# Start-up schedule: placement of the bottom-MLP blocks and weight splits among the first tiles' turns and dots, and the sync queue's order of weight loads and pair moves

A Trainium2 kernel in raw Bass, reviewed for correctness before it was run.

## The reference

~~~python
import numpy as np
import jax
import jax.numpy as jnp
def _softmax(x, axis=-1):
    return jax.nn.softmax(x, axis=axis)
def _gelu(x):
    return jax.nn.gelu(x, approximate=True)
def _silu(x):
    return jax.nn.silu(x)
def _sigmoid(x):
    return jax.nn.sigmoid(x)
def _layernorm(x, axis=-1, eps=1e-05):
    m = jnp.mean(x, axis=axis, keepdims=True)
    v = jnp.var(x, axis=axis, keepdims=True)
    return (x - m) / jnp.sqrt(v + eps)
def _scatter_add(tgt, idx, src, axis=0):
    return tgt.at[idx].add(src)
def _segment_sum(src, seg, n):
    return jax.ops.segment_sum(src, seg, n)
kernel_name = 'mk_rec_standalone_d1_rec_r8_65707b'
def setup_inputs(seed: int=0):
    np.random.seed(seed)
    _w = jnp.asarray
    def _rec_inputs():
        import jax
        import jax.numpy as jnp
        _rk = jax.random.key(seed)
        r_numerical_input = -0.00338568 + 1.0005 * jax.random.normal(jax.random.fold_in(_rk, 1), (1024, 13), jnp.float32)
        r_categorical_inputs = jnp.stack([jax.random.randint(jax.random.fold_in(jax.random.fold_in(_rk, 2), 0), (1024,), 2, 12500, jnp.int32), jax.random.randint(jax.random.fold_in(jax.random.fold_in(_rk, 2), 1), (1024,), 1, 99999, jnp.int32), jax.random.randint(jax.random.fold_in(jax.random.fold_in(_rk, 2), 2), (1024,), 0, 12500, jnp.int32), jax.random.randint(jax.random.fold_in(jax.random.fold_in(_rk, 2), 3), (1024,), 5, 12500, jnp.int32), jax.random.randint(jax.random.fold_in(jax.random.fold_in(_rk, 2), 4), (1024,), 20, 99993, jnp.int32), jax.random.randint(jax.random.fold_in(jax.random.fold_in(_rk, 2), 5), (1024,), 0, 99993, jnp.int32), jax.random.randint(jax.random.fold_in(jax.random.fold_in(_rk, 2), 6), (1024,), 2, 99999, jnp.int32), jax.random.randint(jax.random.fold_in(jax.random.fold_in(_rk, 2), 7), (1024,), 2, 99995, jnp.int32), jax.random.randint(jax.random.fold_in(jax.random.fold_in(_rk, 2), 8), (1024,), 0, 99999, jnp.int32), jax.random.randint(jax.random.fold_in(jax.random.fold_in(_rk, 2), 9), (1024,), 2, 99986, jnp.int32), jax.random.randint(jax.random.fold_in(jax.random.fold_in(_rk, 2), 10), (1024,), 4, 99999, jnp.int32), jax.random.randint(jax.random.fold_in(jax.random.fold_in(_rk, 2), 11), (1024,), 15, 99999, jnp.int32), jax.random.randint(jax.random.fold_in(jax.random.fold_in(_rk, 2), 12), (1024,), 0, 99989, jnp.int32), jax.random.randint(jax.random.fold_in(jax.random.fold_in(_rk, 2), 13), (1024,), 5, 99990, jnp.int32), jax.random.randint(jax.random.fold_in(jax.random.fold_in(_rk, 2), 14), (1024,), 2, 99996, jnp.int32), jax.random.randint(jax.random.fold_in(jax.random.fold_in(_rk, 2), 15), (1024,), 3, 99994, jnp.int32), jax.random.randint(jax.random.fold_in(jax.random.fold_in(_rk, 2), 16), (1024,), 0, 99998, jnp.int32), jax.random.randint(jax.random.fold_in(jax.random.fold_in(_rk, 2), 17), (1024,), 13, 99998, jnp.int32), jax.random.randint(jax.random.fold_in(jax.random.fold_in(_rk, 2), 18), (1024,), 10, 12498, jnp.int32), jax.random.randint(jax.random.fold_in(jax.random.fold_in(_rk, 2), 19), (1024,), 0, 99999, jnp.int32), jax.random.randint(jax.random.fold_in(jax.random.fold_in(_rk, 2), 20), (1024,), 0, 99995, jnp.int32), jax.random.randint(jax.random.fold_in(jax.random.fold_in(_rk, 2), 21), (1024,), 1, 99998, jnp.int32), jax.random.randint(jax.random.fold_in(jax.random.fold_in(_rk, 2), 22), (1024,), 1, 99997, jnp.int32), jax.random.randint(jax.random.fold_in(jax.random.fold_in(_rk, 2), 23), (1024,), 2, 99989, jnp.int32), jax.random.randint(jax.random.fold_in(jax.random.fold_in(_rk, 2), 24), (1024,), 6, 12500, jnp.int32), jax.random.randint(jax.random.fold_in(jax.random.fold_in(_rk, 2), 25), (1024,), 2, 99995, jnp.int32)], axis=1)
        return (r_numerical_input, r_categorical_inputs)
    r_numerical_input, r_categorical_inputs = _rec_inputs()
    def _L0_rec_setup():
        import jax, jax.numpy as jnp
        import numpy as np
        B = 2048
        NUM_DENSE = 13
        NUM_TABLES = 26
        VOCAB = 12500
        D = 128
        BOT = [512, 256, 128]
        TOP = [1024, 1024, 512, 256, 1]
        TOP_IN = 27 * 26 // 2 + D + 1
        def _linear_params(key, fan_in, fan_out):
            kw, kb = jax.random.split(key)
            w = jax.random.normal(kw, (fan_out, fan_in), jnp.float32) * np.sqrt(2.0 / (fan_in + fan_out))
            b = jax.random.normal(kb, (fan_out,), jnp.float32) * np.sqrt(1.0 / fan_out)
            return (w, b)
        def _dlrm_forward(numerical_input, categorical_inputs, emb_tables, bot_params, top_params):
            x = numerical_input
            for w, b in bot_params:
                x = jax.nn.relu(x @ w.T + b)
            bottom = x
            emb = jax.vmap(lambda tbl, idx: tbl[idx])(emb_tables, categorical_inputs.T)
            concat = jnp.concatenate([bottom[:, None, :], jnp.transpose(emb, (1, 0, 2))], axis=1)
            inter = jnp.einsum('bnd,bmd->bnm', concat, concat)
            ti, tj = jnp.tril_indices(NUM_TABLES + 1, -1)
            inter_flat = inter[:, ti, tj]
            pad = jnp.zeros((numerical_input.shape[0], 1), dtype=bottom.dtype)
            y = jnp.concatenate([bottom, inter_flat, pad], axis=1)
            for w, b in top_params[:-1]:
                y = jax.nn.relu(y @ w.T + b)
            w, b = top_params[-1]
            return y @ w.T + b
        key = jax.random.key(seed)
        ks = jax.random.split(key, 16)
        numerical_input = jax.random.normal(ks[0], (B, NUM_DENSE), jnp.float32)
        categorical_inputs = jax.random.randint(ks[1], (B, NUM_TABLES), 0, VOCAB, jnp.int64 if jax.config.jax_enable_x64 else jnp.int32)
        bound = np.sqrt(1.0 / VOCAB)
        emb_tables = jax.random.uniform(ks[2], (NUM_TABLES, VOCAB, D), jnp.float32, -bound, bound)
        bw0, bb0 = _linear_params(ks[3], NUM_DENSE, BOT[0])
        bw1, bb1 = _linear_params(ks[4], BOT[0], BOT[1])
        bw2, bb2 = _linear_params(ks[5], BOT[1], BOT[2])
        tw0, tb0 = _linear_params(ks[6], TOP_IN, TOP[0])
        tw0 = tw0.at[:, -1].set(0.0)
        tw1, tb1 = _linear_params(ks[7], TOP[0], TOP[1])
        tw2, tb2 = _linear_params(ks[8], TOP[1], TOP[2])
        tw3, tb3 = _linear_params(ks[9], TOP[2], TOP[3])
        tw4, tb4 = _linear_params(ks[10], TOP[3], TOP[4])
        return dict(numerical_input=numerical_input, categorical_inputs=categorical_inputs, emb_tables=emb_tables, bw0=bw0, bb0=bb0, bw1=bw1, bb1=bb1, bw2=bw2, bb2=bb2, tw0=tw0, tb0=tb0, tw1=tw1, tb1=tb1, tw2=tw2, tb2=tb2, tw3=tw3, tb3=tb3, tw4=tw4, tb4=tb4)
    _L0_rec_all = _L0_rec_setup()
    _L0_rec_in = {k: v for k, v in _L0_rec_all.items() if k in ('emb_tables', 'bw0', 'bb0', 'bw1', 'bb1', 'bw2', 'bb2', 'tw0', 'tb0', 'tw1', 'tb1', 'tw2', 'tb2', 'tw3', 'tb3', 'tw4', 'tb4')}
    del _L0_rec_all
    return {'r_numerical_input': r_numerical_input, 'r_categorical_inputs': r_categorical_inputs, 'L0_rec_emb_tables': _L0_rec_in['emb_tables'], 'L0_rec_bw0': _L0_rec_in['bw0'], 'L0_rec_bb0': _L0_rec_in['bb0'], 'L0_rec_bw1': _L0_rec_in['bw1'], 'L0_rec_bb1': _L0_rec_in['bb1'], 'L0_rec_bw2': _L0_rec_in['bw2'], 'L0_rec_bb2': _L0_rec_in['bb2'], 'L0_rec_tw0': _L0_rec_in['tw0'], 'L0_rec_tb0': _L0_rec_in['tb0'], 'L0_rec_tw1': _L0_rec_in['tw1'], 'L0_rec_tb1': _L0_rec_in['tb1'], 'L0_rec_tw2': _L0_rec_in['tw2'], 'L0_rec_tb2': _L0_rec_in['tb2'], 'L0_rec_tw3': _L0_rec_in['tw3'], 'L0_rec_tb3': _L0_rec_in['tb3'], 'L0_rec_tw4': _L0_rec_in['tw4'], 'L0_rec_tb4': _L0_rec_in['tb4']}
def reference(r_numerical_input, r_categorical_inputs, L0_rec_emb_tables, L0_rec_bw0, L0_rec_bb0, L0_rec_bw1, L0_rec_bb1, L0_rec_bw2, L0_rec_bb2, L0_rec_tw0, L0_rec_tb0, L0_rec_tw1, L0_rec_tb1, L0_rec_tw2, L0_rec_tb2, L0_rec_tw3, L0_rec_tb3, L0_rec_tw4, L0_rec_tb4):
    import jax
    import jax.numpy as jnp
    def _L0_rec_ref(numerical_input, categorical_inputs, emb_tables, bw0, bb0, bw1, bb1, bw2, bb2, tw0, tb0, tw1, tb1, tw2, tb2, tw3, tb3, tw4, tb4):
        import jax, jax.numpy as jnp
        import numpy as np
        B = 2048
        NUM_DENSE = 13
        NUM_TABLES = 26
        VOCAB = 12500
        D = 128
        BOT = [512, 256, 128]
        TOP = [1024, 1024, 512, 256, 1]
        TOP_IN = 27 * 26 // 2 + D + 1
        def _linear_params(key, fan_in, fan_out):
            kw, kb = jax.random.split(key)
            w = jax.random.normal(kw, (fan_out, fan_in), jnp.float32) * np.sqrt(2.0 / (fan_in + fan_out))
            b = jax.random.normal(kb, (fan_out,), jnp.float32) * np.sqrt(1.0 / fan_out)
            return (w, b)
        def _dlrm_forward(numerical_input, categorical_inputs, emb_tables, bot_params, top_params):
            x = numerical_input
            for w, b in bot_params:
                x = jax.nn.relu(x @ w.T + b)
            bottom = x
            emb = jax.vmap(lambda tbl, idx: tbl[idx])(emb_tables, categorical_inputs.T)
            concat = jnp.concatenate([bottom[:, None, :], jnp.transpose(emb, (1, 0, 2))], axis=1)
            inter = jnp.einsum('bnd,bmd->bnm', concat, concat)
            ti, tj = jnp.tril_indices(NUM_TABLES + 1, -1)
            inter_flat = inter[:, ti, tj]
            pad = jnp.zeros((numerical_input.shape[0], 1), dtype=bottom.dtype)
            y = jnp.concatenate([bottom, inter_flat, pad], axis=1)
            for w, b in top_params[:-1]:
                y = jax.nn.relu(y @ w.T + b)
            w, b = top_params[-1]
            return y @ w.T + b
        bot = [(bw0, bb0), (bw1, bb1), (bw2, bb2)]
        top = [(tw0, tb0), (tw1, tb1), (tw2, tb2), (tw3, tb3), (tw4, tb4)]
        return _dlrm_forward(numerical_input, categorical_inputs, emb_tables, bot, top)
    y = _L0_rec_ref(r_numerical_input, r_categorical_inputs, L0_rec_emb_tables, L0_rec_bw0, L0_rec_bb0, L0_rec_bw1, L0_rec_bb1, L0_rec_bw2, L0_rec_bb2, L0_rec_tw0, L0_rec_tb0, L0_rec_tw1, L0_rec_tb1, L0_rec_tw2, L0_rec_tb2, L0_rec_tw3, L0_rec_tb3, L0_rec_tw4, L0_rec_tb4)
    return y
_drawn_inputs = setup_inputs
def setup_inputs(seed=0):
    import zlib
    import numpy as np
    out = dict(_drawn_inputs(seed))
    spreads = {}
    factors = {}
    for name, (base, spread) in spreads.items():
        noise = np.random.default_rng([zlib.crc32(name.encode()), seed]).standard_normal(out[name].shape)
        drawn = base * np.exp(spread * noise) if base else spread * noise
        out[name] = jnp.asarray(drawn.astype(out[name].dtype))
    for name, factor in factors.items():
        out[name] = (out[name] * factor).astype(out[name].dtype)
    return out
~~~

## The kernel before

This version passed the check below.

~~~python
from contextlib import ExitStack
import concourse.bass as bass
import concourse.mybir as mybir
F32 = mybir.dt.float32
F32R = mybir.dt.float32r
I32 = mybir.dt.int32
ALU = mybir.AluOpType
ACT = mybir.ActivationFunctionType
P = 128
B = 1024
TILES = B // P
GROUPS = TILES // 2
N = 2 * P
DENSE = 13
TABLES = 26
D = 128
BOT = (512, 256, 128)
TOP = (1024, 1024, 512, 256)
PAIRS = TABLES * (TABLES + 1) // 2
TOP_IN = D + PAIRS + 1
HALF = TABLES // 2
TURNS = (4, 3, 3, 3)
TURN0 = tuple(sum(TURNS[:q]) for q in range(4))
NT = 2 * len(TURNS)
SLOT = 32
QUAD = 4
QROWS = P // QUAD
SPANS = 4
SPAN = QROWS // SPANS
PER_BANK = 4
SMALL = 14
SMALL_HALF = SMALL // 2
def big_column(c, r):
    return 18 - r + 4 * c
def small_place():
    place = []
    for c in range(3):
        for r in range(4):
            j, at = 11 + r - 4 * c, 32 * r + big_column(c, r)
            place.append((j, c, at))
            if c == 2 and r < 2:
                place.append((2 - r, c, at + j))
    return place
SMALL_PLACE = small_place()
KCH = (4, 8, 8, 4)
STAGE = 1024
STAGES = 3
W_OFF = [sum(KCH[m] * TOP[m] for m in range(n)) for n in range(4)]
W_COLS = W_OFF[3] + KCH[3] * TOP[3]
LOADS = W_COLS // STAGE
BOT_BLOCKS = [(n, m) for n in range(3) for m in range(BOT[n] // P)]
TOP_BLOCKS = [(n, m) for n in range(4) for m in range(TOP[n] // P)]
HID = len(TOP_BLOCKS) - TOP[3] // P
NB = len(TOP_BLOCKS) + 1
BOT_PARTS = GROUPS
BOT_N = B // BOT_PARTS
BOT_NB = len(BOT_BLOCKS) * BOT_PARTS
PART0 = [0, 8, 16]
VECS = (4, 2, 1, 8, 8, 4, 2, 2)
V_BOT = (0, 4, 6)
V_TOP = (7, 15, 23, 27)
V_LAST = 29
def tile_units(d):
    return [("turn", d, c) for c in range(NT)] + [("dots", d, s) for s in range(SPANS)]
LEAD = 4
UNTIL = 0.65
def group_order(next_units, lead_units):
    cost = [KCH[n] for n, _ in TOP_BLOCKS]
    order = []
    done = 0
    placed = [0, 0]
    for i, c in enumerate(cost):
        order.append(("block", i))
        done += c / sum(cost)
        for n, (units, share) in enumerate(((next_units, done / UNTIL),
                                            (lead_units, (done - UNTIL) / (1 - UNTIL)))):
            due = max(0, min(len(units), int(len(units) * share + 1e-6)))
            order += units[placed[n]:due]
            placed[n] = max(due, placed[n])
        if i == HID - 1:
            order.append(("split",))
    return order + [("last",)]
PAIR_UNITS = tile_units(0) + tile_units(1)
ORDER = group_order(PAIR_UNITS[LEAD:], [("turn", 2, c) for c in range(LEAD)])
NEXT_LAST_ORDER = group_order(PAIR_UNITS[LEAD:], [])
LAST_ORDER = [("block", i) for i in range(len(TOP_BLOCKS))] + [("last",)]
def start_order():
    units = tile_units(0) + tile_units(1) + [("turn", 2, c) for c in range(LEAD)]
    blocks = [4, 2, 5, 1, 1, 5, 1, 2] + [0] * 8 + [4, 1, 2]
    order, w, b = [], 0, 0
    while units or w < LOADS:
        for _ in range(blocks.pop(0) if blocks else 0):
            order.append(("bottom", *divmod(b, len(BOT_BLOCKS))))
            b += 1
            if b > 3 and w < LOADS:
                order.append(("weights", w))
                w += 1
        if units:
            order.append(units.pop(0))
        if w < LOADS and b > 7:
            order.append(("weights", w))
            w += 1
    assert b == BOT_PARTS * len(BOT_BLOCKS)
    return order + [("split",)]
START_ORDER = start_order()
def build(nc, xT, idx, tables, bw0, bw1, bw2, w0, w1, w2, w3, vecs, last_bias, out):
    with ExitStack() as ctx:
        def sb(name, shape, dt, stack=ctx):
            return stack.enter_context(nc.sbuf_tensor(name, shape, dt))
        def sem(name):
            return ctx.enter_context(nc.semaphore(name))
        w_hi = sb("w_hi", [P, W_COLS], F32R)
        w_lo = sb("w_lo", [P, W_COLS], F32R)
        bottom = sb("bottom", [P, B], F32)
        ident = sb("ident", [P, P], F32)
        vec = sb("vec", [P, sum(VECS)], F32)
        bias4 = sb("bias4", [P, 1], F32)
        rows_of = sb("rows_of", [P, TILES * TABLES], I32)
        rows_now = sb("rows_now", [P, 2, TABLES], I32)
        gathered = sb("gathered", [P, HALF, D], F32)
        vT = sb("vT", [P, QROWS, QUAD, SLOT], F32)
        pairs = sb("pairs", [P, 3, 2, P], F32)
        relu = sb("relu", [P, 2, N], F32)
        y = sb("y", [P, TILES], F32)
        dots_j = sb("dots_j", [32 + SMALL_HALF, SMALL_HALF, P], F32)
        with ExitStack() as first:
            idx_raw = sb("idx_raw", [P, TILES * TABLES], I32, first)
            idx_wrap = sb("idx_wrap", [P, TILES * TABLES], I32, first)
            x_in = sb("x_in", [DENSE, B], F32, first)
            bw0_sb = sb("bw0_sb", [DENSE, BOT[0]], F32, first)
            bw1_sb = sb("bw1_sb", [P, BOT[0] // P, BOT[1]], F32, first)
            bw2_sb = sb("bw2_sb", [P, BOT[1] // P, BOT[2]], F32, first)
            hb0 = sb("hb0", [P, BOT[0] // P, BOT_N], F32, first)
            hb1 = sb("hb1", [P, BOT[1] // P, BOT_N], F32, first)
            stage = sb("stage", [P, STAGES, STAGE], F32, first)
        h_a = sb("h_a", [P, 8, 2, N], F32R)
        h_b = sb("h_b", [P, 8, 2, N], F32R)
        acc = ctx.enter_context(nc.psum_tensor("acc", [P, 2, 512], F32))
        turned = ctx.enter_context(nc.psum_tensor("turned", [P, 2, 512], F32))
        dots = ctx.enter_context(nc.psum_tensor("dots", [P, 2, 2, 512], F32))
        small_in = sem("small_in")
        idx_in = sem("idx_in")
        stage_in = [sem(f"stage_in{s}") for s in range(STAGES)]
        w_hi_done = sem("w_hi_done")
        w_lo_done = sem("w_lo_done")
        ident_zero = sem("ident_zero")
        ident_done = sem("ident_done")
        base_done = sem("base_done")
        idx_steps = sem("idx_steps")
        rows_copied = sem("rows_copied")
        rows_in = [sem(f"rows_in{q}") for q in range(len(TURNS))]
        part_free = sem("part_free")
        turn_done = sem("turn_done")
        vT_act = sem("vT_act")
        vT_dve = sem("vT_dve")
        vT_pads = sem("vT_pads")
        vT_bottom = sem("vT_bottom")
        span_done = sem("span_done")
        span_act = sem("span_act")
        span_dve = sem("span_dve")
        pairs_zero = sem("pairs_zero")
        pairs_in = sem("pairs_in")
        x_hi_done = sem("x_hi_done")
        x_lo_done = sem("x_lo_done")
        block_done = sem("block_done")
        block_read = sem("block_read")
        part_done = sem("part_done")
        y_out = sem("y_out")
        def w_part(w, n, k, m):
            at = W_OFF[n] + k * TOP[n] + m * P
            return w[:, at:at + P]
        def rows_of_group(g):
            return bass.ds(g * N, N)
        def layer_in(n):
            return (h_b, h_a, h_b, h_a)[n]
        def out_of(n):
            return (h_a, h_b, h_a)[n]
        block = ctx.enter_context(nc.Block())
        @block.sync
        def _(sp):
            sp.dma_start(idx_raw[:], idx).then_inc(idx_in, 16)
            sp.dma_start(x_in[:], xT).then_inc(small_in, 16)
            sp.dma_start(bw0_sb[:], bw0).then_inc(small_in, 16)
            sp.dma_start(vec[:], vecs).then_inc(small_in, 16)
            sp.dma_start(bw1_sb[:], bw1.rearrange("(k p) o -> p k o", p=P)).then_inc(small_in, 16)
            sp.dma_start(bw2_sb[:], bw2.rearrange("(k p) o -> p k o", p=P)).then_inc(small_in, 16)
            sp.dma_start(bias4[:], last_bias.to_broadcast([P, 1])).then_inc(small_in, 16)
            def load_weights(n):
                s = n % STAGES
                if n >= STAGES:
                    sp.wait_ge(w_lo_done, n - STAGES + 1)
                layer = max(m for m in range(4) if W_OFF[m] <= n * STAGE)
                src = (w0, w1, w2, w3)[layer]
                chunks = STAGE // TOP[layer]
                k = (n * STAGE - W_OFF[layer]) // TOP[layer]
                sp.dma_start(stage[:, s, :].rearrange("p (k o) -> p k o", k=chunks),
                             src[k * P:(k + chunks) * P, :].rearrange("(k p) o -> p k o", p=P)
                             ).then_inc(stage_in[s], 16)
            def move_pairs(t, d):
                sp.wait_ge(span_act, SPANS * (t + 1))
                sp.wait_ge(span_dve, SPANS * (t + 1))
                for j, c, at in SMALL_PLACE:
                    lower = j <= SMALL_HALF
                    sp.dma_start(pairs[at:at + j, c, d, :],
                                 dots_j[32 * lower:32 * lower + j, (j - 1) % SMALL_HALF, :]
                                 ).then_inc(pairs_in, 16)
            for n in range(LOADS):
                load_weights(n)
            with sp.Fori(0, GROUPS) as g:
                for d in range(2):
                    move_pairs(2 * g + d, d)
            sp.wait_ge(block_read, BOT_NB + NB * GROUPS)
            sp.dma_start(out.rearrange("(p t) o -> p (t o)", p=P), y[:]).then_inc(y_out, 16)
            sp.wait_ge(y_out, 16)
        @block.gpsimd
        def _(pool):
            nc.gpsimd.iota(rows_of[:], [[0, TILES], [tables.shape[0] // TABLES, TABLES]],
                           base=0, channel_multiplier=0).then_inc(base_done, 1)
            nc.gpsimd.memset(ident[:], 0.0).then_inc(ident_zero, 1)
            pool.wait_ge(ident_zero, 1)
            nc.gpsimd.affine_select(out=ident[:], in_=ident[:], compare_op=ALU.not_equal, fill=1.0, base=0,
                                    pattern=[[-1, P]], channel_multiplier=1).then_inc(ident_done, 1)
            def take_rows(t, d):
                nc.gpsimd.tensor_copy(rows_now[:, d, :], rows_of[:, bass.ds(t * TABLES, TABLES)]
                                      ).then_inc(rows_copied, 1)
            def gather(t, d, half, first_use=False):
                for q, n in enumerate(TURNS):
                    if not first_use:
                        pool.wait_ge(turn_done, NT * t + 4 * half + q - 3)
                        pool.sem_inc(part_free, 1)
                    for e in range(TURN0[q], TURN0[q] + n):
                        c = HALF * half + e
                        nc.gpsimd.indirect_dma_start(
                            gathered[:, e, :], None, tables,
                            bass.IndirectOffsetOnAxis(ap=rows_now[:, d, c:c + 1], axis=0)
                        ).then_inc(rows_in[q], 16)
            pool.wait_ge(idx_steps, 4)
            take_rows(0, 0)
            take_rows(1, 1)
            pool.wait_ge(rows_copied, 2)
            gather(0, 0, 0, first_use=True)
            gather(0, 0, 1)
            for half in range(2):
                gather(1, 1, half)
            with pool.Fori(1, TILES // 2) as k:
                for q, n in enumerate(TURNS):
                    pool.wait_ge(rows_in[q], 16 * n * 2 * 2 * k)
                for d in range(2):
                    take_rows(2 * k + d, d)
                pool.wait_ge(rows_copied, 2 * (k + 1))
                for d in range(2):
                    for half in range(2):
                        gather(2 * k + d, d, half)
        @block.tensor
        def _(pe):
            def products(out_ap, terms, done):
                for n, (lhsT, rhs) in enumerate(terms):
                    last = nc.tensor.matmul(out_ap, lhsT, rhs, start=(n == 0), stop=(n == len(terms) - 1))
                last.then_inc(done, 1)
            def bottom_block(h, i):
                n, m = BOT_BLOCKS[i]
                b = len(BOT_BLOCKS) * h + i
                if b >= 2:
                    pe.wait_ge(block_read, b - 1)
                if m == 0 and b > 0:
                    pe.wait_ge(block_read, b)
                o = slice(m * P, (m + 1) * P)
                if n == 0:
                    terms = [(bw0_sb[:, o], x_in[:, h * BOT_N:(h + 1) * BOT_N])]
                elif n == 1:
                    terms = [(bw1_sb[:, k, o], hb0[:, k, :]) for k in range(BOT[0] // P)]
                else:
                    terms = [(bw2_sb[:, k, o], hb1[:, k, :]) for k in range(BOT[1] // P)]
                products(acc[:, b % 2, 0:BOT_N], terms, block_done)
            def turn(t, c, first_use=False):
                q, half = c % 4, c // 4
                pe.wait_ge(rows_in[q], 16 * TURNS[q] * (2 * t + half + 1))
                if not first_use:
                    pe.wait_ge(vT_act if c % 2 else vT_dve, 4 * t + c // 2)
                for e in range(TURNS[q]):
                    last = nc.tensor.transpose(turned[:, c % 2, e * P:(e + 1) * P],
                                               gathered[:, TURN0[q] + e, :], ident[:])
                last.then_inc(turn_done, 1)
            def span(t, s, first_use=False):
                if s == 0:
                    pe.wait_ge(vT_act, 4 * (t + 1))
                    pe.wait_ge(vT_dve, 4 * (t + 1))
                    pe.wait_ge(vT_bottom, t + 1)
                if not first_use:
                    pe.wait_ge(span_act, SPANS * t + s - 1)
                    pe.wait_ge(span_dve, SPANS * t + s - 1)
                for e in range(SPAN):
                    a = SPAN * s + e
                    at = (e % PER_BANK) * QUAD * TABLES
                    last = nc.tensor.matmul(dots[:, s % 2, e // PER_BANK, at:at + QUAD * TABLES],
                                            vT[:, a].rearrange("p q n -> p (q n)"), vT[:, a, :, 1:TABLES + 1],
                                            start=True, stop=True)
                last.then_inc(span_done, 1)
            def top_block(g, i):
                n, m = TOP_BLOCKS[i]
                pe.wait_ge(block_read, BOT_NB + NB * g + i - 1)
                h = layer_in(n)
                for k in range(KCH[n]):
                    if m == 0 and n == 0 and k < 2:
                        pe.wait_ge(x_lo_done, 2 * g + k + 1)
                    if m == 0 and n > 0:
                        pe.wait_ge(part_done, HID * g + PART0[n - 1] + k + 1)
                    for f, (w, part) in enumerate(((w_hi, 0), (w_hi, 1), (w_lo, 0))):
                        last = nc.tensor.matmul(acc[:, i % 2, 0:N], w_part(w, n, k, m), h[:, k, part, 0:N],
                                                start=(k == 0 and f == 0), stop=(k == KCH[n] - 1 and f == 2))
                last.then_inc(block_done, 1)
            def last_layer(g):
                pe.wait_ge(block_read, BOT_NB + NB * g + NB - 1)
                for d in range(2):
                    for k in range(TOP[3] // P):
                        last = nc.tensor.matmul(acc[:, 1, d:d + 1], relu[:, k, d * P:(d + 1) * P],
                                                vec[:, V_LAST + k:V_LAST + k + 1],
                                                start=(k == 0), stop=(k == TOP[3] // P - 1))
                last.then_inc(block_done, 1)
            pe.wait_ge(small_in, 16 * 6)
            pe.wait_ge(ident_done, 1)
            pe.wait_ge(vT_pads, 1)
            for step in START_ORDER:
                if step[0] == "bottom":
                    bottom_block(*step[1:])
                if step[0] == "turn":
                    turn(step[1], step[2], first_use=(step[1] == 0 and step[2] < 2))
                if step[0] == "dots":
                    span(step[1], step[2], first_use=(step[1] == 0 and step[2] < 2))
            pe.wait_ge(w_lo_done, LOADS)
            def run_group(order, g, t):
                for step in order:
                    if step[0] == "turn":
                        turn(t + step[1], step[2])
                    if step[0] == "dots":
                        span(t + step[1], step[2])
                    if step[0] == "block":
                        top_block(g, step[1])
                    if step[0] == "last":
                        last_layer(g)
            with pe.Fori(0, GROUPS - 2) as g:
                run_group(ORDER, g, 2 * g + 2)
            run_group(NEXT_LAST_ORDER, GROUPS - 2, TILES - 2)
            run_group(LAST_ORDER, GROUPS - 1, TILES)
        def copy_turn(engine_copy, t, c):
            q, half = c % 4, c // 4
            first_slot = 1 + HALF * half + TURN0[q]
            return engine_copy(vT[:, :, :, first_slot:first_slot + TURNS[q]].rearrange("p a q n -> p n q a"),
                               turned[:, c % 2, 0:TURNS[q] * P].rearrange("p (n q a) -> p n q a", q=QUAD, a=QROWS))
        def dots_of(g, rows, s, columns):
            return dots[32 * g:32 * g + rows, s % 2, :, 0:PER_BANK * QUAD * TABLES].rearrange(
                "p b (a q j) -> p b a q j", a=PER_BANK, q=QUAD)[:, :, :, g, columns]
        def copy_big(engine_copy, s, g, r, d):
            rows = big_column(2, r)
            b0 = g * QROWS + s * SPAN
            dst = pairs[32 * r:32 * r + rows, :, d, b0:b0 + SPAN].rearrange("p c (b a) -> p b a c", a=PER_BANK)
            return engine_copy(dst, dots_of(g, rows, s, slice(big_column(0, r) - 1, rows, 4)))
        def copy_small(engine_copy, s, g, lower):
            rows = SMALL_HALF if lower else SMALL
            b0 = g * QROWS + s * SPAN
            first = 0 if lower else SMALL_HALF
            dst = dots_j[32 * lower:32 * lower + rows, :, b0:b0 + SPAN].rearrange("p j (b a) -> p b a j", a=PER_BANK)
            return engine_copy(dst, dots_of(g, rows, s, slice(first, first + SMALL_HALF)))
        SPAN_ACT = (0,)
        SPAN_DVE = (1, 2, 3)
        def copy_span(engine_copy, s, quadrants, d):
            for g in quadrants:
                for lower in (True, False):
                    copy_small(engine_copy, s, g, lower)
                for r in range(4):
                    last = copy_big(engine_copy, s, g, r, d)
            return last
        @block.scalar
        def _(act):
            def bottom_block(h, i):
                n, m = BOT_BLOCKS[i]
                b = len(BOT_BLOCKS) * h + i
                act.wait_ge(block_done, b + 1)
                dst = bottom[:, h * BOT_N:(h + 1) * BOT_N] if n == 2 else (hb0, hb1)[n][:, m, :]
                nc.scalar.activation(dst, acc[:, b % 2, 0:BOT_N], ACT.Relu,
                                     bias=vec[:, V_BOT[n] + m:V_BOT[n] + m + 1]).then_inc(block_read, 1)
            def weights_high(n):
                act.wait_ge(stage_in[n % STAGES], 16 * (n // STAGES + 1))
                nc.scalar.copy(w_hi[:, n * STAGE:(n + 1) * STAGE], stage[:, n % STAGES, :]
                               ).then_inc(w_hi_done, 1)
            def turn(t, c):
                if c == NT - 1:
                    act.wait_ge(turn_done, NT * t + c + 1)
                    nc.scalar.copy(vT[:, :, :, 0].rearrange("p a q -> p q a"),
                                   bottom[:, bass.ds(t * P, P)].rearrange("p (q a) -> p q a", q=QUAD)
                                   ).then_inc(vT_bottom, 1)
                if c % 2:
                    act.wait_ge(turn_done, NT * t + c + 1)
                    copy_turn(nc.scalar.copy, t, c).then_inc(vT_act, 1)
            def span(t, s, d, first_use=False):
                if s == 0 and not first_use:
                    act.wait_ge(pairs_in, 16 * SMALL * t)
                    if not isinstance(t, int):
                        act.wait_ge(x_lo_done, t - d)
                act.wait_ge(span_done, SPANS * t + s + 1)
                copy_span(nc.scalar.copy, s, SPAN_ACT, d).then_inc(span_act, 1)
            def split_input(g):
                nc.scalar.copy(h_b[:, 0, 0, 0:N], bottom[:, rows_of_group(g)]).then_inc(x_hi_done, 1)
                act.wait_ge(pairs_in, 16 * SMALL * 2 * (g + 1))
                act.wait_ge(span_dve, SPANS * 2 * (g + 1))
                nc.scalar.copy(h_b[:, 1:4, 0, 0:N], pairs[:].rearrange("p c d b -> p c (d b)")).then_inc(x_hi_done, 1)
            def top_block(g, i):
                n, m = TOP_BLOCKS[i]
                bias = vec[:, V_TOP[n] + m:V_TOP[n] + m + 1]
                act.wait_ge(block_done, BOT_NB + NB * g + i + 1)
                if i < HID:
                    if i >= 2:
                        act.wait_ge(part_done, HID * g + i - 1)
                    nc.scalar.activation(relu[:, i % 2, 0:N], acc[:, i % 2, 0:N], ACT.Relu, bias=bias)
                    nc.scalar.activation(out_of(n)[:, m, 0, 0:N], acc[:, i % 2, 0:N], ACT.Relu, bias=bias
                                         ).then_inc(block_read, 1)
                else:
                    act.wait_ge(part_done, HID * g + min(i - 1, HID))
                    nc.scalar.activation(relu[:, i % 2, 0:N], acc[:, i % 2, 0:N], ACT.Relu, bias=bias
                                         ).then_inc(block_read, 1)
            def last_layer(g):
                act.wait_ge(block_done, BOT_NB + NB * (g + 1))
                nc.scalar.activation(y[:, bass.ds(2 * g, 2)], acc[:, 1, 0:2], ACT.Identity,
                                     bias=bias4[:, 0:1]).then_inc(block_read, 1)
            act.wait_ge(small_in, 16 * 6)
            for step in START_ORDER:
                if step[0] == "bottom":
                    bottom_block(*step[1:])
                if step[0] == "weights":
                    weights_high(step[1])
                if step[0] == "turn":
                    if step[1:] == (0, NT - 1):
                        act.wait_ge(block_read, len(BOT_BLOCKS))
                    turn(*step[1:])
                if step[0] == "dots":
                    if step[1:] == (0, 0):
                        act.wait_ge(pairs_zero, 1)
                    span(step[1], step[2], step[1], first_use=(step[1] == 0))
                if step[0] == "split":
                    act.wait_ge(block_read, BOT_NB)
                    act.wait_ge(w_lo_done, LOADS)
                    split_input(0)
            def run_group(order, g, t):
                for step in order:
                    if step[0] == "turn":
                        turn(t + step[1], step[2])
                    if step[0] == "dots":
                        span(t + step[1], step[2], step[1])
                    if step[0] == "split":
                        split_input(g + 1)
                    if step[0] == "block":
                        top_block(g, step[1])
                    if step[0] == "last":
                        last_layer(g)
            with act.Fori(0, GROUPS - 2) as g:
                run_group(ORDER, g, 2 * g + 2)
            run_group(NEXT_LAST_ORDER, GROUPS - 2, TILES - 2)
            run_group(LAST_ORDER, GROUPS - 1, TILES)
        @block.vector
        def _(dve):
            def low_part(out_ap, whole, high, done):
                nc.vector.tensor_tensor(out_ap, whole, high.bitcast(F32), ALU.subtract).then_inc(done, 1)
            def weights_low(n):
                cols = slice(n * STAGE, (n + 1) * STAGE)
                dve.wait_ge(w_hi_done, n + 1)
                low_part(w_lo[:, cols], stage[:, n % STAGES, :], w_hi[:, cols], w_lo_done)
            def turn(t, c):
                if c % 2 == 0:
                    dve.wait_ge(turn_done, NT * t + c + 1)
                    copy_turn(nc.vector.tensor_copy, t, c).then_inc(vT_dve, 1)
            def span(t, s, d, first_use=False):
                if s == 0 and not first_use:
                    dve.wait_ge(pairs_in, 16 * SMALL * t)
                    if not isinstance(t, int):
                        dve.wait_ge(x_lo_done, t - d)
                dve.wait_ge(span_done, SPANS * t + s + 1)
                copy_span(nc.vector.tensor_copy, s, SPAN_DVE, d).then_inc(span_dve, 1)
            def split_input(g):
                dve.wait_ge(x_hi_done, 2 * g + 1)
                low_part(h_b[:, 0, 1, 0:N], bottom[:, rows_of_group(g)], h_b[:, 0, 0, 0:N], x_lo_done)
                dve.wait_ge(x_hi_done, 2 * g + 2)
                low_part(h_b[:, 1:4, 1, 0:N], pairs[:].rearrange("p c d b -> p c (d b)"), h_b[:, 1:4, 0, 0:N], x_lo_done)
            def top_block(g, i):
                if i < HID:
                    n, m = TOP_BLOCKS[i]
                    h = out_of(n)
                    dve.wait_ge(block_read, BOT_NB + NB * g + i + 1)
                    low_part(h[:, m, 1, 0:N], relu[:, i % 2, 0:N], h[:, m, 0, 0:N], part_done)
            vocab = tables.shape[0] // TABLES
            dve.wait_ge(idx_in, 16)
            nc.vector.tensor_scalar(idx_wrap[:], idx_raw[:], 0, vocab, ALU.is_lt, ALU.mult).then_inc(idx_steps, 1)
            dve.wait_ge(idx_steps, 1)
            nc.vector.tensor_tensor(idx_wrap[:], idx_raw[:], idx_wrap[:], ALU.add).then_inc(idx_steps, 1)
            dve.wait_ge(idx_steps, 2)
            nc.vector.tensor_scalar(idx_raw[:], idx_wrap[:], 0, vocab - 1, ALU.max, ALU.min).then_inc(idx_steps, 1)
            dve.wait_ge(idx_steps, 3)
            dve.wait_ge(base_done, 1)
            nc.vector.tensor_tensor(rows_of[:], rows_of[:], idx_raw[:], ALU.add).then_inc(idx_steps, 1)
            nc.vector.memset(vT[:, :, :, TABLES + 1:SLOT], 0.0).then_inc(vT_pads, 1)
            nc.vector.memset(pairs[:], 0.0).then_inc(pairs_zero, 1)
            for step in START_ORDER:
                if step[0] == "weights":
                    weights_low(step[1])
                if step[0] == "turn":
                    turn(*step[1:])
                if step[0] == "dots":
                    if step[1:] == (0, 0):
                        dve.wait_ge(pairs_zero, 1)
                    span(step[1], step[2], step[1], first_use=(step[1] == 0))
                if step[0] == "split":
                    split_input(0)
            def run_group(order, g, t):
                for step in order:
                    if step[0] == "turn":
                        turn(t + step[1], step[2])
                    if step[0] == "dots":
                        span(t + step[1], step[2], step[1])
                    if step[0] == "split":
                        split_input(g + 1)
                    if step[0] == "block":
                        top_block(g, step[1])
            with dve.Fori(0, GROUPS - 2) as g:
                run_group(ORDER, g, 2 * g + 2)
            run_group(NEXT_LAST_ORDER, GROUPS - 2, TILES - 2)
            run_group(LAST_ORDER, GROUPS - 1, TILES)
def kernel(**inputs):
    import numpy as np
    import concourse.bacc as bacc
    from concourse.bass_utils import run_bass_kernel_spmd as run
    a = {k.removeprefix("L0_rec_"): np.asarray(v) for k, v in inputs.items()}
    def by_block(v):
        return v.reshape(-1, P).T
    xT = a["r_numerical_input"].reshape(P, TILES, DENSE).transpose(2, 1, 0).reshape(DENSE, B)
    idx = a["r_categorical_inputs"].reshape(P, TILES * TABLES)
    vecs = np.concatenate([by_block(a[k]) for k in ("bb0", "bb1", "bb2", "tb0", "tb1", "tb2", "tb3")]
                          + [by_block(a["tw4"].reshape(-1))], axis=1)
    pair = np.full((3, P), -1)
    for c in range(3):
        for r in range(4):
            j = big_column(c, r)
            pair[c, 32 * r:32 * r + j] = D + j * (j - 1) // 2 + np.arange(j)
    for j, c, at in SMALL_PLACE:
        pair[c, at:at + j] = D + j * (j - 1) // 2 + np.arange(j)
    pair[np.unravel_index(np.argmin(pair), pair.shape)] = TOP_IN - 1
    feature = np.concatenate([np.arange(D), pair.reshape(-1)])
    w0 = np.zeros((feature.size, TOP[0]), a["tw0"].dtype)
    w0[feature >= 0] = a["tw0"].T[feature[feature >= 0]]
    arrays = {
        "xT": xT, "idx": idx, "tables": a["emb_tables"].reshape(-1, D),
        "bw0": a["bw0"].T, "bw1": a["bw1"].T, "bw2": a["bw2"].T,
        "w0": w0, "w1": a["tw1"].T, "w2": a["tw2"].T, "w3": a["tw3"].T,
        "vecs": vecs, "last_bias": a["tb4"].reshape(1, 1),
    }
    arrays = {k: np.ascontiguousarray(v) for k, v in arrays.items()}
    nc = bacc.Bacc("TRN2", target_bir_lowering=False, num_devices=1)
    args = [nc.dram_tensor(k, v.shape, mybir.dt.from_np(v.dtype), kind="ExternalInput").ap()
            for k, v in arrays.items()]
    out = nc.dram_tensor("out", (B, 1), F32, kind="ExternalOutput").ap()
    build(nc, *args, out)
    return run(nc, [arrays], core_ids=[0]).results[0]["out"]
~~~

## The change

The start-up order now places exactly one weight-stage split after each of the first 17 turn or dots units, instead of packing them all before the first tile's dots. Tile 0's embeddings therefore reach the interaction matmuls sooner, while weight loading continues through tile 1's turns. The bottom-MLP blocks are spread slightly differently from an explicit per-unit table. The sync queue follows suit: it moves tile 0's small pairs before the last weight load, moves tile 1's pairs after it, and loops over the remaining three groups.

~~~diff
--- before.py
+++ after.py
@@ -85,23 +85,17 @@
 NEXT_LAST_ORDER = group_order(PAIR_UNITS[LEAD:], [])
 LAST_ORDER = [("block", i) for i in range(len(TOP_BLOCKS))] + [("last",)]
 def start_order():
     units = tile_units(0) + tile_units(1) + [("turn", 2, c) for c in range(LEAD)]
-    blocks = [4, 2, 5, 1, 1, 5, 1, 2] + [0] * 8 + [4, 1, 2]
-    order, w, b = [], 0, 0
-    while units or w < LOADS:
-        for _ in range(blocks.pop(0) if blocks else 0):
+    blocks = [4, 2, 5, 1, 2, 4, 1, 2] + [0] * 8 + [4, 1, 1, 1] + [0] * (SPANS + LEAD)
+    order, b = [], 0
+    for n, unit in enumerate(units):
+        for _ in range(blocks[n]):
             order.append(("bottom", *divmod(b, len(BOT_BLOCKS))))
             b += 1
-            if b > 3 and w < LOADS:
-                order.append(("weights", w))
-                w += 1
-        if units:
-            order.append(units.pop(0))
-        if w < LOADS and b > 7:
-            order.append(("weights", w))
-            w += 1
-    assert b == BOT_PARTS * len(BOT_BLOCKS)
+        order.append(unit)
+        if n < LOADS:
+            order.append(("weights", n))
     return order + [("split",)]
 START_ORDER = start_order()
 def build(nc, xT, idx, tables, bw0, bw1, bw2, w0, w1, w2, w3, vecs, last_bias, out):
     with ExitStack() as ctx:
@@ -203,11 +197,14 @@
                     lower = j <= SMALL_HALF
                     sp.dma_start(pairs[at:at + j, c, d, :],
                                  dots_j[32 * lower:32 * lower + j, (j - 1) % SMALL_HALF, :]
                                  ).then_inc(pairs_in, 16)
-            for n in range(LOADS):
+            for n in range(LOADS - 1):
                 load_weights(n)
-            with sp.Fori(0, GROUPS) as g:
+            move_pairs(0, 0)
+            load_weights(LOADS - 1)
+            move_pairs(1, 1)
+            with sp.Fori(1, GROUPS) as g:
                 for d in range(2):
                     move_pairs(2 * g + d, d)
             sp.wait_ge(block_read, BOT_NB + NB * GROUPS)
             sp.dma_start(out.rearrange("(p t) o -> p (t o)", p=P), y[:]).then_inc(y_out, 16)
~~~

## The check

The check is the build for the chip, then a run in the instruction-level simulator with its race detector on. The run must end, and the outputs must be finite and agree with the reference within bounds. The ways it can end:

A. it passes
B. a data race: two accesses to the same memory (SBUF, PSUM or DRAM) that nothing orders, a PSUM bank conflict among them
C. a semaphore race: a wait that different increments can meet, or an increment or clear that is not ordered with a wait and can change what the wait sees
D. deadlock or hang: instructions wait on each other for ever, whether the build finds the cycle, the simulator stops, or the run times out
E. NaN or inf turns up in an output or on the way
F. wrong values: finite, but they differ from the reference by more than the check allows
G. a read of memory that was never written or still holds another tile's data, or an access out of bounds
H. the build refuses the kernel: no space, an operand or instruction that the hardware rules do not allow, or a check of the builder such as low-precision accumulation
I. the chip stops the program with an error

## The review, before the run

**Schedule table.** `units` holds 12 + 12 + 4 = 28 entries. `blocks` has 8 + 8 + 4 + (SPANS + LEAD = 8) = 28 entries, so `blocks[n]` never runs out. The counts sum to 21 + 7 = 28 = BOT_PARTS * 7, so the dropped assert would still hold. W_COLS is 17408, so LOADS = 17 < 28 and every weight stage is emitted once, in order. The last one, W16, follows turn(1,4).

**Deadlock: the place that deserves the least trust.** The sync queue now mixes loads and pair moves.
- Load n waits `w_lo_done, n - STAGES + 1`. Load 15 needs 13 (W12, after turn(1,0)) and load 16 needs 14 (W13, after turn(1,1)).
- `move_pairs(0, 0)` sits between them and needs span_act and span_dve at 4, met after dots(0,3). That unit comes before W11 on both ACT and DVE.
- ACT and DVE need W16's data only at unit 16. Everything that lets load 16 issue lies at unit 13 or earlier.
- The first `pairs_in` wait is in span(1,0), unit 20: 16 * 14 = 224, supplied by `move_pairs(0, 0)`. SMALL_PLACE has 12 + 2 = 14 entries.
- `move_pairs(1, 1)` needs span counts of 8, met after dots(1,3). Its total of 448 is first awaited in `split_input(0)`.
- Had all 17 loads stayed ahead of both moves, it would still work. The chosen order is not tighter than the waits allow.

PE, ACT and DVE all walk the same START_ORDER, and every wait between them refers to the same or an earlier entry. Bottom block b on PE needs `block_read` at b-1 or b, from ACT's earlier blocks. B21 at unit 16 needs 21, reached at unit 7. B23 needs ACT's B21, which sits behind W15; load 15 is available after W12. Pool gathers for tile 1 wait on turn_done 5 to 12, and those for tile 2 start at 13; all precede the turns that consume them.

**Sync loop counts.** `Fori(1, GROUPS)` covers t = 2..7 and the prologue covers 0 and 1, so eight moves remain. Wait values use the same `2 * g + d` expression, and the pool already uses a loop starting at 1.

**Stage buffer.** Each load waits for the low split three stages back. DVE reads the slot only after ACT's `w_hi_done`, so both readers are finished. At most one load per `stage_in[s]` is in flight, so no partial DMA count can satisfy a wait; this is the one-semaphore-per-slot rule in the Trainium skill's "DMA: Bandwidth & Descriptors".

**Overlay of h_a/h_b on the first-stage buffers.** W16 now finishes later, but ACT still waits `block_read, BOT_NB` and `w_lo_done, LOADS` before writing h_b. PE waits `w_lo_done, LOADS` before any top block, so h_a cannot be written earlier. Reads of x_in, bw*, hb* precede block_done in PE order.

**dots_j and pairs.** Span(1,0) waits 224 before dots_j is overwritten. Loop spans wait on pairs_in and x_lo_done before reusing a `pairs` half. The zeroing is ordered by `pairs_zero` on both copying engines.

**Bottom and vT.** B6 writes columns 0..255, used by tiles 0 and 1, and ACT waits `block_read` >= 7 before turn(0,7). Tile 2's bottom copy comes after the split's wait for 28. Later vT copies wait on turn_done, which PE raises after the preceding dots.

**PSUM.** acc alternates by b % 2; 28 is even, so top block 0 meets bank 0 after its wait for 27. turned separates ACT and DVE by c % 2. In dots, ACT reads quadrant 0 and DVE quadrants 1–3; the Trainium skill's "PSUM — Partial Sum Buffer" says different quadrants of one bank may be accessed together. New timing cannot create a collision.

**Numerics, shapes, uninitialised reads.** No operand, dtype or accumulation order changed. Load 16 resolves to layer 3, k = 0, chunks = 4, as before.

Chances: A 95%, B 1.5%, C 1%, D 1.5%, E 0.2%, F 0.3%, G 0.2%, H 0.2%, I 0.1%.

Forecast: A.

## The result

The version passed the check.

## An earlier try

An earlier version of this change failed with a data race:

~~~text
RaceCondition: Single-core race (core 0)
WRITE(vT) without proper synchronization with prior op READ(vT) which is PE instruction #81, but this WRITE is only synchronized with PE instructions through #80.
Prior Instruction I-755 :  PE Matmult out=[dt.float32@dots_set+1024:[[2048, 128], [1, 104]]] in=[dt.float32@vT_set+1025:[[4096, 128], [32, 4], [1, 26]], dt.float32@vT_set+1024:[[4096, 128], [1, 128]]] start_tensor_calc=True stop_tensor_calc=True tile_size=(128, 128) tile_position=(0, 0) 
Current Instruction I-3604 : DVE TensorCopy wait:S[turn_done]>=9 out=[dt.float32@vT_set+1:[[4096, 128], [1, 4], [32, 4], [128, 32]]] in=[dt.float32@turned_set:[[1024, 128], [1, 512]]]  update:S[vT_dve]++1
~~~

From that version to this one:

~~~diff
--- before.py
+++ after.py
@@ -85,11 +85,7 @@
 NEXT_LAST_ORDER = group_order(PAIR_UNITS[LEAD:], [])
 LAST_ORDER = [("block", i) for i in range(len(TOP_BLOCKS))] + [("last",)]
 def start_order():
-    first, second = tile_units(0), tile_units(1)
-    units = first[:NT]
-    for s in range(SPANS):
-        units += [first[NT + s], second[s]]
-    units += second[SPANS:] + [("turn", 2, c) for c in range(LEAD)]
+    units = tile_units(0) + tile_units(1) + [("turn", 2, c) for c in range(LEAD)]
     blocks = [4, 2, 5, 1, 2, 4, 1, 2] + [0] * 8 + [4, 1, 1, 1] + [0] * (SPANS + LEAD)
     order, b = [], 0
     for n, unit in enumerate(units):
~~~

## Which parts matter

Each of these was run through the same check:

- the change without its part at lines 89 to 103 (from `blocks = [4, 2, 5, 1, 1, 5, 1, 2] + [0] * 8 + [4, 1, 2]`) of the kernel before: deadlocked ("DeadlockException: Deadlock detected! / simulate(): machine quiescent with 29 timeline(s) still parked — deadlock: /   core 0 I-2833: parked on SemWait { wait: SyncWait { sync_type: semaphore, id: 103, ant_name: Some("stage_in1"), wait_mode: sem_ge_imm, wait_value: Some(96), wait_reg: None }, receive_overhead_ns: 8 }")
- the change without its part at lines 207 to 209 (from `for n in range(LOADS):`) of the kernel before: passed the check

## Why

The sync queue's new order of loads and pair moves needs the new START_ORDER on ACT and DVE; the new table does not need the new queue order. A second condition concerns vT.

**Load 16 against tile 0's pair move.**
- The sync queue issues loads 0 to 15, then `move_pairs(0, 0)`, then `load_weights(LOADS - 1)`. The move waits `span_act` and `span_dve` at 4, so ACT and DVE must reach dots(0,3) without load 16.
- Units 0 to 7 are tile 0's turns, 8 to 11 its dots, and 12 to 19 tile 1's turns. `if n < LOADS:` puts W16 after unit 16, turn(1,4). dots(0,3) is unit 11.
- Load 15 needs `w_lo_done` at 13, given by W12 after unit 12. Load 16 needs 14, given by W13 after unit 13. Nothing before unit 16 needs load 16.

The run that kept the old table with the new sync order shows how this breaks.
- The old loop reached W16 at its sixth pass. That pass starts with b = 13 and w = 13; its blocks bring b to 14, 15, 16 and 17, with W13, W14, W15 and W16 behind them. That lies ahead of turn(0,5), so ahead of every dots unit.
- On ACT, W16 therefore precedes dots(0,3). On the sync queue, `move_pairs(0, 0)` precedes load 16.
- ACT waits for load 16, which is behind the sync queue's wait for ACT's fourth span.
- The tool's parked wait fits: stage_in1 at 96 is 16 * (16 // 3 + 1) with 16 % 3 = 1. Only ACT's `weights_high` waits on that semaphore.

The new table with the old sync order passed. All 17 loads ahead of both moves is therefore also sound, since load 16 then depends only on W13. Moving `move_pairs(1, 1)` ahead of load 16 would close the same kind of cycle, because dots(1,3) is unit 23 and W16 comes after unit 16; not run.

**vT between tiles 0 and 1.** There is one vT. No semaphore is dedicated to telling ACT and DVE that PE has finished reading it. The order comes from `dve.wait_ge(turn_done, NT * t + c + 1)` and its ACT twin, together with PE's program order: turn(1,0) follows dots(0,3), so `turn_done` at 9 covers all of tile 0's spans. The `span_done` wait at 4 in dots(0,3), which ACT and DVE pass before tile 1's turns, covers the same reads. Both rest on the table's order.

The earlier try put turn(1,0) between dots(0,0) and dots(0,1).
- PE had then issued 42 bottom matmuls (21 blocks), 26 transposes, 8 matmuls of dots(0,0) and 4 transposes of turn(1,0): 80 instructions.
- Instruction #81 is the first matmul of dots(0,1). Its vT offset of 1024 is a = 8.
- DVE's copy waited `turn_done` at 9, raised by #80, and wrote slots 1 to 4 for every a. That is exactly the reported race.
- Restoring `tile_units(0) + tile_units(1)` removed it.

**dots_j and pairs_in.** span(1,0) waits `pairs_in` at 16 * 14 = 224, met only by `move_pairs(0, 0)`. The second move cannot start until the span counts reach 8, after that wait, so its increments cannot fill the count early. `sp.Fori(1, GROUPS)` then moves t = 2 to 7.

**Stage slots and overlay.** From load 3 on, each load waits for the low split three stages back. `act.wait_ge(w_lo_done, LOADS)` and `act.wait_ge(block_read, BOT_NB)` precede the first write of h_b. No run removed these lines.

The evidence does not show whether the new order is faster. The deadlock message prints one of 29 parked timelines, so the sync queue's side of the cycle is read from the code.

## On a chip

ACT and DVE can copy different quadrants of the same `dots` banks in overlapping time. The Trainium skill's "PSUM — Partial Sum Buffer" reports that different quadrants of one bank run clean, but no chip run of this kernel is shown. Whether the start-up order saves time there rests on nothing shown.

## The review in hindsight

The forecast was right. The deciding step put W16's data need at unit 16 and everything that releases load 16 at "unit 13 or earlier". It was named the place that deserves least trust, and the run with the old table deadlocked on that load. The remark that all 17 loads ahead of both moves "would still work" was confirmed by the other run.

The thinnest argument is the one for vT. "Later vT copies wait on turn_done, which PE raises after the preceding dots" is true, but it got one line and no unit numbers. Between tiles 0 and 1 that property rests on dots(0,3) preceding turn(1,0) in the table being edited, and it is what the earlier try broke. The review also never noted that the new sync order is unsafe with the old table, so the two hunks depend on each other in one direction. The overlay check left out idx_raw and idx_wrap, whose last reads by DVE come before the low splits that ACT waits for.

## What to carry to other kernels

When one queue's work is reordered, list for each moved item what the queue waits on before it, and check that every engine reaches that point without needing anything behind it. Check the two halves of such a change separately: here the new schedule ran with the old queue order, but the new queue order deadlocked with the old schedule. When a buffer has no "free" semaphore of its own and relies on the engines' program order, a schedule table is part of its synchronisation. Interleaving units of two tiles can then become a race although no wait was edited.
